# A change to a kernel

A Trainium2 kernel in raw Bass. Each change is traced through the code before it is run; then its result is given, and at the end why.

## The inputs

From the reference program:

~~~python
kernel_name = 'mk_conv_attn_hybrid_d4_conv_nhwc128_c0e06e'
~~~

The reference program's inputs, by name, type and shape:

~~~text
x: float32 [4, 64, 64, 128]
L0_conv_w_qkv: float32 [128, 384]
L0_conv_b_qkv: float32 [384]
L0_conv_w_dw: float32 [384, 1, 3, 3]
L0_conv_b_dw: float32 [384]
L0_conv_pconv_off_w: float32 [4, 32, 32, 3, 3]
L0_conv_w_off: float32 [4, 18, 128]
L0_conv_b_off: float32 [4, 18]
L0_conv_pconv_mask_w: float32 [32, 32, 3, 3]
L0_conv_w_mask: float32 [9, 128]
L0_conv_b_mask: float32 [9]
L0_conv_w_proj: float32 [128, 128]
L0_conv_b_proj: float32 [128]
L1_conv_w_qkv: float32 [128, 384]
L1_conv_w_out: float32 [128, 128]
L1_conv_b_out: float32 [128]
L1_conv_ln_scale: float32 [128]
L2_attn_Wq: float32 [128, 128]
L2_attn_bq: float32 [128]
L2_attn_Wk: float32 [128, 128]
L2_attn_bk: float32 [128]
L2_attn_Wv: float32 [128, 128]
L2_attn_bv: float32 [128]
L2_ffn_gate_w: float32 [64, 128]
L2_ffn_gate_b: float32 [64]
L2_ffn_weight1: float32 [64, 129, 512]
L2_ffn_weight2: float32 [64, 513, 128]
L3_attn_W: float32 [384, 128]
L3_attn_b: float32 [384]
L3_ffn_sigma: float32 [16]
L3_ffn_phi: float32 [4096, 16]
L3_ffn_M_u: float32 [4, 3, 128, 128]
L3_ffn_M_phi_plus: float32 [4, 16, 128, 128]
L3_ffn_M_phi_minus: float32 [4, 16, 128, 128]
L3_ffn_log_weights: float32 [4]
L3_ffn_gumbel: float32 [4]
~~~

## The kernel

This version passes the check below. Parts that the changes do not touch are left out, as marked.

~~~python
from contextlib import ExitStack
import numpy as np
import concourse.bass as bass
from concourse import mybir
F32 = mybir.dt.float32
F32R = mybir.dt.float32r
U32 = mybir.dt.uint32
I32 = mybir.dt.int32
ALU = mybir.AluOpType
ACT = mybir.ActivationFunctionType
AX = mybir.AxisListType.X
P = 128
BATCH, H, W, C = 4, 64, 64, 128
N = H * W
NT = N // P
GROUPS, HC, TAPS = 4, 32, 9
GT = GROUPS * TAPS
CORNERS = 4
TH = H + 1
REC = CORNERS * 2 * HC
PH = H + 2
NG = N // 512
OFFS = 2 * GT + TAPS
QUERY = GT + GT * CORNERS
META = QUERY + C
SIZES = 4
FILTERS, LAGS = 16, 3
CH = 64
FREQ = 64
def bcast(row, n):
    return row.unsqueeze(0).broadcast_to([n, row.shape[0]])
class Stage:
# ... lines 33 to 45 left out
    def sb(self, name, shape, dt=F32):
        return self.ctx.enter_context(self.nc.sbuf_tensor(f"{self.name}_{name}", shape, dt))
    def psum(self, name, shape):
        return self.ctx.enter_context(self.nc.psum_tensor(f"{self.name}_{name}", shape, F32))
    def sem(self, name):
        self.sems.append(self.nc.alloc_semaphore(f"{self.name}_{name}"))
        return self.sems[-1]
class Chain:
    def __init__(self, eng, sem, gate, base=0):
        self.eng, self.sem, self.gate, self.base, self.n = eng, sem, gate, base, 0
# ... lines 56 to 102 left out
def first_layers(nc, A, x, x_chan, records, meta, mid, out):
    AHEAD = 4
# ... lines 105 to 108 left out
    with ExitStack() as ctx:
        st = Stage(nc, ctx, "l01")
# ... lines 111 to 116 left out
        a_chan = area[:, R1:R1 + N]
        k_img, q_img = area[:, R1:R1 + N], area[:, R2:R2 + N]
        pads = [area[:, R3 + i * PH * PH:R3 + (i + 1) * PH * PH].rearrange("p (a b) -> p a b", b=PH) for i in range(3)]
# ... lines 120 to 131 left out
        wq_s = st.sb("wq", [P, 3 * C])
# ... lines 133 to 190 left out
        a_chan0 = rec[:, 2:4, :, :].rearrange("p r k d -> p (r k d)")[:, N:2 * N]
# ... lines 192 to 203 left out
        s_first = st.sem("first")
        s_edge0 = st.sem("edge0")
        s_edge1 = st.sem("edge1")
        a_x = st.sem("a_x")
        a_job = st.sem("a_job")
        a_act = st.sem("a_act")
# ... lines 210 to 217 left out
        a_dw = st.sem("a_dw")
        a_shift = st.sem("a_shift")
        a_form = st.sem("a_form")
        a_eff = st.sem("a_eff")
# ... lines 222 to 227 stand in the diff
        a_qst = st.sem("a_qst")
        a_mst = st.sem("a_mst")
        a_rec = st.sem("a_rec")
        a_dve = st.sem("a_dve")
        s_row = [st.sem(f"row{i}") for i in range(AHEAD)]
# ... lines 233 to 271 left out
        TOP, BOTTOM = (0, H // 2), (H // 2, H)
# ... lines 273 to 300 left out
        def acted(b):
            return b * PA + (VF if b else 0)
# ... lines 303 to 308 left out
        def after(jobs, kind, at=NG - 1):
# ... lines 310 to 315 left out
        FIRST = {kind: min(n for n, j in enumerate(lj) if j[0] == kind) for kind, _, _ in lj}
# ... lines 317 to 329 left out
        block = ctx.enter_context(nc.Block())
        SHIFTS = ((0, 0, H), (1, 0, H), (2, 0, H))
# ... lines 332 to 359 stand in the diff
                    if b == 2 and slot in (1, 2, 3):
                        keep(1, slot)
                    if slot == 17:
                        if b == 0:
                            for i, rows in enumerate((TOP, BOTTOM)):
# ... lines 365 to 367 left out
                        sp.wait_ge(a_dw, b * 3 + 1)
                        shift(sp, SHIFTS if b else SHIFTS_SP)
# ... lines 370 to 375 stand in the diff
                        sp.dma_start(meta[b:b + 1, t0:NT, :, 0:GT].rearrange("o t p m -> (o p) t m"), index[:, t0:NT, :]).then_inc(a_mst, 16)
                        sp.dma_start(meta[b:b + 1, t0:NT, :, GT:QUERY].rearrange("o t p m -> (o p) t m"), weight[:, t0:NT, :]).then_inc(a_mst, 16)
# ... lines 378 to 381 left out
            def keep(b, part, rows=(0, H)):
                half, dy = part // 2, part % 2
                kept = kv_t if b else kv_t0
                y0, y1 = rows
                for g in range(GROUPS):
                    x0 = 1 + HC * half
                    dst = cells_of(b)[g, 1 - dy + y0:1 - dy + y1, x0:x0 + HC, dy, :].rearrange("y x d -> x y d")
                    src = kept[HC * g:HC * g + HC, 2 * y0 + half:2 * y1:2, :, :].rearrange("p y a d -> p y (a d)")
                    sp.dma_start(dst, src).then_inc(a_rec, 16)
            def linear(b):
                for slot in range(LG):
                    if slot == 0:
                        for i in range(2):
                            sp.wait_ge(s_done[i], 16 * (NT // 2) * (b + 1))
                        if b + 2 < BATCH:
                            sp.wait_ge(a_act, acted(b + 3))
# ... lines 398 to 402 left out
                        sp.dma_start(w_s, A["l1_w_qkv"].rearrange("c (f d) -> c f d", d=C)).then_inc(l_x, 16)
                        sp.dma_start(wo_s, A["l1_w_out"]).then_inc(l_x, 16)
                        sp.dma_start(ls_s, bcast(A["l1_ln_scale"], P)).then_inc(l_x, 16)
                        sp.dma_start(bl_s, A["l1_b_out"].broadcast_to([P, C])).then_inc(l_x, 16)
# ... lines 407 to 413 left out
            first = points(0)
            next(first)
            for dst, src in ((gm_s, A["gmean"]), (bq_s, A["l0_b_qkv"]), (bd_s, A["l0_b_dw"])):
                sp.dma_start(dst[:, :], src).then_inc(s_first, 16)
            sp.dma_start(wd_s[:, :, :], A["l0_w_dw"].rearrange("(f p) k -> p f k", p=P)).then_inc(s_first, 16)
            for dst, src in ((id_s, A["ident"]), (cx_s, A["cx"]), (base_s, A["base"]), (cy_s, A["cy"]), (ct_s, A["ctile"])):
                sp.dma_start(dst[:, :], src).then_inc(s_const, 16)
            sp.dma_start(bo_s[:, 0:2 * GT], bcast(A["l0_b_off"], P)).then_inc(s_const, 16)
# ... lines 422 to 497 left out
        def _(pe):
            pe.wait_ge(s_first, FIRSTS)
            def points(b):
                done_act, done_offs, pj = acted(b), b * NG, plan(b)
                for slot in range(PG):
# ... lines 503 to 510 left out
                    if slot == 3:
                        pe.wait_ge(a_x, loaded(b))
# ... lines 513 to 519 left out
                    for n, (kind, at, own) in enumerate(pj):
# ... lines 521 to 523 left out
                        if n >= NB:
                            if pj[n - NB][0] == "offs":
                                pe.wait_ge(a_offs, done_offs + n - NB + 1 - taken(pj, n - NB + 1))
                            else:
                                pe.wait_ge(a_act, done_act + taken(pj, n - NB + 1))
                        elif b in (1, 2):
                            pe.wait_ge(a_offs, done_offs)
                        if kind == "qkv":
# ... lines 532 to 534 left out
                            last = pe.matmul(bank[:, :], wn_s[:, f * P:f * P + P], (a_chan if b else a_chan0)[:, g * 512:g * 512 + 512], start=True, stop=True)
                        if kind == "vf":
                            if at == 0:
                                pe.wait_ge(a_diag, TAPS)
                            pe.wait_ge(a_act, NG + at + 2)
                            for t in range(TAPS):
                                last = pe.matmul(bank[:, :], taps[t], window(2, at, t), start=t == 0, stop=t == TAPS - 1)
                        if kind == "qt":
                            if at == 0 and b == 0:
                                pe.wait_ge(a_qtop, 1)
                            if at == int(b == 0):
                                pe.wait_ge(a_dw, b * 3 + 1)
                            for t in range(4):
                                i = 4 * at + t
# ... lines 549 to 558 stand in the diff
                            last = pe.matmul(o, wc_s[:, :], q_img[:, at * 512:at * 512 + 512], start=False, stop=True)
                        if kind == "offs":
                            pe.wait_ge(a_act, done_act + taken(pj, after(pj, "offc", at)))
# ... lines 562 to 643 left out
        @block.scalar
        def _(act):
            def points(b):
                pj = plan(b)
                for slot in range(PG):
                    if slot == 4:
                        act.wait_ge(a_var, b + 1)
                        act.activation(sc[:, 2:3], sc[:, 4:5], ACT.Sqrt).then_inc(a_std, 1)
                    if slot == 8 and b == 0:
                        act.wait_ge(a_form, 1)
# ... lines 654 to 665 stand in the diff
                        act.activation(off[:, t0:NT, 2 * GT:OFFS], off[:, t0:NT, 2 * GT:OFFS], ACT.Sigmoid).then_inc(a_sig, 1)
                    for n, (kind, at, own) in enumerate(pj):
# ... lines 668 to 671 left out
                        if kind == "qkv":
# ... lines 673 to 675 left out
                            ins = act.activation(pads[f][:, 1 + 8 * g:9 + 8 * g, 1:1 + W], bank[:, :].rearrange("p (a b) -> p a b", b=W),
                                                 ACT.Identity, bias=bn_s[:, f:f + 1])
                        if kind == "qt":
                            if at == 0 and b == 0:
                                for t in range(AHEAD):
                                    act.activation(row[t][:, QUERY:META], bank[:, t * P:t * P + P], ACT.Copy, scale=-float(HC) ** -0.5)
# ... lines 682 to 691 left out
                        ins.then_inc(a_act, 1)
# ... lines 693 to 762 left out
        def _(dve):
            dve.wait_ge(s_first, FIRSTS)
            step_a = Chain(dve, a_dve, s_gate[2])
# ... lines 766 to 786 left out
            def filtered_whole(f, dst, rows=(0, H), t0=0, t1=TAPS):
                y0, y1 = rows
                to = dst.rearrange("p (a b) -> p a b", b=W)[:, y0:y1, :]
                for t in range(t0, t1):
                    win = pads[f][:, t // 3 + y0:t // 3 + y1, t % 3:t % 3 + W]
                    if t == 0:
                        step_a(dve.tensor_scalar(to, win, wd_s[:, f, 0:1], bd_s[:, f:f + 1], ALU.mult, ALU.add))
                    else:
                        step_a(dve.scalar_tensor_tensor(to, win, wd_s[:, f, t:t + 1], to, ALU.mult, ALU.add))
            def filtered(f, g, dst):
                acc = ps_c[:, :].rearrange("p (a b) -> p a b", b=W)
                to = dst[:, g * 512:g * 512 + 512].rearrange("p (a b) -> p a b", b=W)
# ... lines 799 to 801 left out
            def points(b):
# ... lines 803 to 811 left out
                def margin(y0, y1):
                    return dve.memset(pads[0][2 * HC:3 * HC, 1 + y0:1 + y1, W - 1], 0.0)
# ... lines 814 to 827 left out
                def located(part, t0, t1, work, rows, weights):
                    n, at = t1 - t0, slice(t0, t1)
                    py, px, level, above, y0, x0 = work
                    lower, upper = level, above
                    wgt = weights.rearrange("p t (k c) -> p t k c", c=CORNERS)
# ... lines 833 to 855 left out
                for slot in range(PG):
# ... lines 857 to 860 left out
                    if slot == 4:
                        scaling(step_a, a_std, a_nm, b)
                        dve.tensor_scalar(wn_s[:, :], wq_s[:, :], sc[:, 2:3], None, ALU.mult).then_inc(a_norm, 1)
                        for pad in pads:
                            dve.memset(pad[:, 0, :], 0.0)
                            dve.memset(pad[:, PH - 1, :], 0.0)
                            dve.memset(pad[:, 1:1 + H, 0], 0.0)
                            ins = dve.memset(pad[:, 1:1 + H, PH - 1], 0.0)
                        step_a(ins)
# ... lines 870 to 872 left out
                    if slot == 7 and b == 0:
                        dve.wait_ge(a_act, NG)
                        filtered_whole(1, k_img)
                        blocks_of(1)
                        dve.wait_ge(a_act, taken(pj, after(pj, "vf", NG // 2 - 1)))
                        blocks_of(2, TOP)
                        filtered_whole(2, v_img0, (VF * 8, H))
                        dve.wait_ge(a_act, taken(pj, after(pj, "qkv", (0, NG - 1))))
                        filtered_whole(0, q_img, TOP, 0, 7)
                        dve.wait_ge(a_act, taken(pj, after(pj, "vf", VF - 1)))
# ... lines 883 to 889 stand in the diff
                        for part in range(5):
                            located(part, 0, AHEAD, early[0:6], early[6], early_w)
                        dve.wait_ge(a_act, taken(pj, after(pj, "qt", 0)))
                        for t in range(AHEAD):
# ... lines 894 to 902 stand in the diff
                            if f == 0:
                                dve.wait_ge(a_act, acted(b) + min(NG, g + 2))
                            elif g == 0:
                                dve.wait_ge(a_act, acted(b) + (3 * NG if f == 1 else PA))
# ... lines 907 to 924 left out
                    if slot == 38:
                        dve.sem_inc(a_meta, 1)
                    yield
            def linear(b):
# ... lines 929 to 932 left out
                for slot in range(LG):
# ... lines 934 to 937 left out
                    if slot == 9:
# ... lines 939 to 941 left out
                        dve.tensor_copy(nmean, sc[:, 3:4].broadcast_to([P, P])).then_inc(l_nm, 1)
# ... lines 943 to 1016 left out
            first = points(0)
# ... lines 1018 to 1020 left out
            for t in range(TILES):
# ... lines 1022 to 1027 left out
                wgt = row[s][:, GT:QUERY]
# ... lines 1029 to 1066 left out
def gate_layer(nc, x, wq_t, wk, wv, bq, bk, bv, gate_t, gate_b, ident, toks, picks, pooled):
    with ExitStack() as ctx:
        st = Stage(nc, ctx, "l2a")
# ... lines 1070 to 1075 left out
        wq_s = st.sb("wq", [P, C])
# ... lines 1077 to 1095 left out
        shift = [st.sb(f"shift{i}", [P, NT]) for i in range(2)]
# ... lines 1097 to 1110 left out
        s_one = st.sem("one")
# ... lines 1112 to 1136 left out
        ROUND = {key: i + 1 for i, key in enumerate((("one", 0), ("one", 1), ("two", 0), ("one", 2), ("two", 1), ("one", 3), ("two", 2), ("two", 3)))}
        OWN = {("one", 0): 14, ("two", 2): 14, ("two", 3): 14}
        block = ctx.enter_context(nc.Block())
# ... lines 1140 to 1142 left out
        def _(sp):
            for dst, src in ((id_s, ident), (wq_s, wq_t), (wk_s, wk), (wv_s, wv), (gw_s, gate_t)):
                sp.dma_start(dst[:, :], src).then_inc(s_const, 16)
            for i, src in enumerate((bq, bk, bv)):
                sp.dma_start(b3_s[:, i:i + 1], src).then_inc(s_const, 16)
            for h in range(2):
                sp.dma_start(gb_s[EXPERTS * h:EXPERTS * h + EXPERTS, :], gate_b).then_inc(s_const, 16)
            for b in range(BATCH):
                for r in (slice(0, P // 2), slice(P // 2, P)):
                    sp.dma_start(toks[r, b, :, :], tiles(x, b)[r, :, :]).then_inc(s_x[b], 16)
            sp.wait_ge(s_pooled, BATCH)
# ... lines 1154 to 1343 left out
def expert_layer(nc, toks, pick, pooled, w1, b1, w2, b2, ident, out):
    with ExitStack() as ctx:
        st = Stage(nc, ctx, "l2b")
# ... lines 1347 to 1376 left out
        s_add = st.sem("add")
        s_out = st.sem("out")
        JOBS = NT // 2
        block = ctx.enter_context(nc.Block())
# ... lines 1381 to 1383 left out
        def _(sp):
            sp.dma_start(id_s[:, :], ident).then_inc(s_const, 16)
            sp.dma_start(b1_s[:, :], b1).then_inc(s_const, 16)
            sp.dma_start(b2_s[:, :], b2).then_inc(s_const, 16)
            for q in range(QUADS):
                r = q % RING
                if q >= RING:
                    sp.wait_ge(s_h, q - RING + 1)
                sp.dma_start(w1_s[r][:, :, :], w1[4 * q:4 * q + 4, 0:C, :].rearrange("e d h -> d e h")).then_inc(s_w1[r], 16)
                if q >= RING:
                    sp.wait_ge(s_o, q - RING + 1)
                sp.dma_start(w2_s[r][:, :, :, :].rearrange("p e k o -> p e (k o)"),
                             w2[4 * q:4 * q + 4, 0:HIDDEN, :].rearrange("e (p k) o -> p e (k o)", k=HCH)).then_inc(s_w2[r], 16)
            for b in range(BATCH):
                if b % 2 == 0:
                    sp.wait_ge(s_oc, QUADS)
                    sp.wait_ge(s_zero, 1)
                for j in range(4):
                    r = EXPERTS * (b % 2) + j
                    sp.dma_start(res[r:r + EXPERTS - 3:4, b, :], res_q[32 * j + b:32 * j + b + 1, :, :]).then_inc(s_res, 16)
            for pair in range(BATCH // 2):
                for part in range(4):
                    sp.wait_ge(s_add, pair * JOBS + (part + 1) * JOBS // 4)
                    t = slice(part * NT // 4, part * NT // 4 + NT // 4)
                    for h in range(2):
                        sp.dma_start(tiles(out, 2 * pair + h)[:, t, :], toks[:, 2 * pair + h, t, :]).then_inc(s_out, 16)
            sp.wait_ge(s_out, 16 * 4 * BATCH)
# ... lines 1411 to 1464 left out
        def _(act):
            for q in range(QUADS):
                act.wait_ge(s_h, q + 1)
                if q >= 2:
                    act.wait_ge(s_t, q - 1)
                act.activation(act_h[q % 2][:, :, :].rearrange("p k m -> p m k"), ps_h[q % 2][:, :].rearrange("p (m k) -> p m k", k=HCH),
                               ACT.Gelu).then_inc(s_gelu, 1)
        @block.gpsimd
        def _(pool):
            pool.memset(res[:, :, :], 0.0).then_inc(s_zero, 1)
        @block.vector
        def _(dve):
            dve.memset(pool_s[:, :, :], 0.0).then_inc(s_pad, 1)
            dve.wait_ge(s_pad, 1)
            dve.tensor_copy(pool_s[:, :, 0:BATCH], pooled[:, :, :].rearrange("p b e -> p e b")).then_inc(s_pad, 1)
            dve.wait_ge(s_const, 48)
            dve.tensor_copy(sel[:, :, :], id_s[0:EXPERTS, 0:EXPERTS].unsqueeze(2).broadcast_to([EXPERTS, EXPERTS, 32])).then_inc(s_pad, 1)
            def copy(q):
                dve.wait_ge(s_t, q + 1)
                if q >= 2:
                    dve.wait_ge(s_o, q - 1)
                dve.tensor_copy(act_t[q % 2][:, :, :].rearrange("p k m -> p (k m)"), ps_t[q % 2][:, :]).then_inc(s_tc, 1)
            def keep(q):
                dve.wait_ge(s_o, q + 1)
                dve.tensor_copy(res_q[:, q, :], ps_o[q % 2][:, :]).then_inc(s_oc, 1)
            for q in range(QUADS + 1):
                if q < QUADS:
                    copy(q)
                if q >= 1:
                    keep(q - 1)
            for pair in range(BATCH // 2):
                for g in range(JOBS):
                    n = pair * JOBS + g
# ... lines 1498 to 1516 stand in the diff
        s_in = st.sem("in")
        s_mat = [st.sem(f"mat{i}") for i in range(SIZES)]
# ... lines 1519 to 1524 left out
        block = ctx.enter_context(nc.Block())
        @block.sync
        def _(sp):
            for dst, src in ((z, bcast(log_weights, P)), (gu, bcast(gumbel, P)), (sg, bcast(sigma, P)), (cin, chunk_in)):
                sp.dma_start(dst[:, :], src).then_inc(s_in, 16)
# ... lines 1530 to 1537 stand in the diff
            act.wait_ge(s_z, 1)
            act.activation(soft[:, :], z[:, :], ACT.Exp, bias=peak[:, :], accum_out=total[:, :]).then_inc(s_exp, 1)
            for _ in range(2):
                act.activation(sg[:, :], sg[:, :], ACT.Sqrt).then_inc(s_root, 1)
                act.wait_ge(s_root, _ + 1)
        @block.vector
        def _(dve):
# ... lines 1545 to 1549 left out
            dve.sem_inc(s_z, 1)
# ... lines 1551 to 1556 left out
            for i in range(SIZES):
                step(dve.tensor_tensor(hard[:, i:i + 1], hard[:, i:i + 1], none[:, :], ALU.mult))
                step(dve.tensor_tensor(none[:, :], none[:, :], hard[:, i:i + 1], ALU.subtract))
            step(dve.tensor_tensor(wgt[:, :], hard[:, :], soft[:, :], ALU.subtract))
            step(dve.tensor_tensor(wgt[:, :], wgt[:, :], soft[:, :], ALU.add))
            step(dve.tensor_scalar(tile_mask[:, :], tin[:, 0, :], hard[:, 0:1], None, ALU.mult))
            step(dve.tensor_scalar(chunk_mask[:, :], cin[:, 0:1], hard[:, 0:1], None, ALU.mult))
            for i in range(1, SIZES):
# ... lines 1565 to 1581 stand in the diff
        toks = [st.sb(f"tok{i}", [P, NT, C]) for i in range(2)]
        chans = [st.sb(f"chan{i}", [P, 2 + N]) for i in range(2)]
        q_c = st.sb("q_c", [P, N])
# ... lines 1585 to 1593 left out
        xin = [st.sb(f"xin{i}", [P, PIECE]) for i in range(2)]
        xout = [st.sb(f"xout{i}", [P, PIECE]) for i in range(3)]
        fresh = k_t
# ... lines 1597 to 1602 stand in the diff
        bqk = st.sb("bqk", [P, 2])
        bv_s = st.sb("bv", [P, C])
        den = st.sb("den", [P, NT])
        lst = st.sb("lst", [P, NT, 6])
        lmv = st.sb("lmv", [P, NT, 2])
        lve = st.sb("lve", [P, NT])
        lrt = st.sb("lrt", [P, NT])
        lsc = st.sb("lsc", [P, NT])
# ... lines 1611 to 1616 stand in the diff
        s_v = st.sem("v")
        s_var = st.sem("var")
        s_std = st.sem("std")
        s_one = st.sem("one")
# ... lines 1621 to 1653 left out
        ROUND = {("one", 0): 1}
# ... lines 1655 to 1658 left out
        block = ctx.enter_context(nc.Block())
# ... lines 1660 to 1664 left out
        def _(sp):
            for dst, src in ((id_s, ident), (cs_s, causal), (bqk, b_qk)):
                sp.dma_start(dst[:, :], src).then_inc(s_const, 16)
            sp.dma_start(w_s[:, :, :], w_t.rearrange("c (f d) -> c f d", d=C)).then_inc(s_const, 16)
            sp.dma_start(bv_s[:, :], b_v.broadcast_to([P, C])).then_inc(s_const, 16)
# ... lines 1670 to 1672 left out
            def pieces(b, two):
                image = normal[b, :, :].rearrange("(c s) d -> c (s d)", s=CH)
                for i in two:
                    n = 1 + 4 * b + i
                    if n >= 2:
                        sp.wait_ge(s_job, AT["f", (n - 3) // 4, (n - 3) % 4 * 4 + 3] + 1 if n > 2 else AT["phi", 0, 1] + 1)
                    for h in range(2):
                        at = HALF * h + PIECE * i
                        sp.dma_start(xin[n % 2][CH * h:CH * h + CH, :], image[:, at:at + PIECE]).then_inc(s_in[n % 2], 16)
            load(0)
            load(1)
            for h in range(2):
                sp.dma_start(dx[CH * h:CH * h + CH, :], dft_x).then_inc(s_in[0], 16)
            sp.dma_start(xin[0][0:CH, :], phi).then_inc(s_in[0], 16)
            for b in range(BATCH):
                sp.wait_ge(s_two, b + 1)
                for r in HALVES:
                    sp.dma_start(tiles(normal, b)[r, :, :], unit[r, :, :]).then_inc(s_unitout, 16)
                sp.wait_ge(s_unitout, b * 32 + 32)
                pieces(b, (0, 1))
                sp.wait_ge(s_res, b + 1)
                for r in HALVES:
                    sp.dma_start(tiles(resid, b)[r, :, :], toks[b % 2][r, :, :]).then_inc(s_out, 16)
                if b + 2 < BATCH:
                    sp.wait_ge(s_out, b * 32 + 32)
                    load(b + 2)
# ... lines 1699 to 1704 stand in the diff
            pe.wait_ge(s_zero, 3)
            for n, (kind, b, g, _) in enumerate(jobs):
# ... lines 1707 to 1710 left out
                if g == 0:
                    if kind == "u":
                        pe.wait_ge(s_one, b + 1)
# ... lines 1714 to 1830 left out
        def _(dve):
# ... lines 1832 to 1844 left out
            def low(kind, b):
                src = q_c if kind == "q" else k_c
# ... lines 1847 to 1849 left out
            def joined(kind, b):
                src = q_c if kind == "q" else k_c
# ... lines 1852 to 1915 left out
def spectral_products(nc, x_hat, phi_hat, mats, ident, dft_phi, dft_in, dft_out, lag_in, y_raw, y_hat):
    with ExitStack() as ctx:
        st = Stage(nc, ctx, "l3p")
# ... lines 1919 to 1927 left out
        to = [st.sb(f"to{i}", [P, P]) for i in range(2)]
# ... lines 1929 to 1939 left out
        s_mat = st.sem("mat")
# ... lines 1941 to 1965 left out
        block = ctx.enter_context(nc.Block())
# ... lines 1967 to 2036 left out
        def _(pool):
            gate = s_gate[1]
            pool.memset(own[:, :, :, :], 0.0).then_inc(s_zero, 1)
            pool.wait_ge(s_mat, 2)
            pool.memset(xs[1], 0.0).then_inc(s_zero, 1)
            pool.wait_ge(s_const, CONSTS)
            pool.wait_ge(s_zero, 2)
            def body(t):
                if t.has(2):
                    if t.has(0):
                        hold(pool, s_psi, t.n + 1, gate)
                    f = four[t.side(2)][:, :, :]
                    pool.tensor_copy(f, fil[:, t.row(2), :].broadcast_to([P, 8, FILTERS])).then_inc(s_four, 1)
                    hold(pool, s_four, 2 * t.n + 5, gate)
                    pool.tensor_tensor(f, f, lag[:, :, :], ALU.mult).then_inc(s_four, 1)
            turns(pool, body)
# ... lines 2053 to 2184 left out
        def _(dve):
            gate = s_gate[4]
            dve.tensor_tensor(joint[:, 0:FILTERS, :], mats[:, 0, :, :], mats[:, 1, :, :], ALU.add).then_inc(s_mat, 1)
            dve.tensor_tensor(joint[:, FILTERS:2 * FILTERS, :], mats[:, 0, :, :], mats[:, 1, :, :], ALU.subtract).then_inc(s_mat, 1)
            for j in range(1, 8, 2):
                dve.wait_ge(s_turn, j + 1)
                dve.tensor_copy(ms[:, 4 * j:4 * j + 4, :].rearrange("p i d -> p (i d)"), ps[j // 2 % 3][:, 1, :]).then_inc(s_msd, 1)
            def keep(t, q):
                hold(dve, s_fill, SETS * t.n + q + 1, gate)
                for h in range(2):
                    x = 8 * q + 4 * h + 2
                    dve.tensor_copy(mix[t.side(0)][:, x:x + 2, :, :].rearrange("p x c e -> p (x c e)"),
                                    ps[(2 * q + h) % 3][:, 1, :]).then_inc(s_setd, 1)
            def image(t, half):
                hold(dve, s_xt, 2 * t.n + half + 1, gate)
                dve.tensor_copy(xs[t.side(0)][:, :, :, 4 * half:4 * half + 4].rearrange("p a m (b r) -> p b a m r", b=2),
                                ps_m[:, :].rearrange("p (b a m r) -> p b a m r", b=2, a=2, r=2)).then_inc(s_xc, 1)
            def body(t):
                if t.has(1):
                    hold(dve, s_psi, t.n + 2, gate)
                    dve.tensor_copy(psi[t.side(1)][:, :], ps_m[:, 0:P]).then_inc(s_psic, 1)
                if t.has(0):
                    for q in range(SETS):
                        keep(t, q)
                        if q in (3, 5):
                            image(t, q // 2 - 1)
            turns(dve, body)
def spectral_return(nc, y_hat, dft_y, chunk_mask, resid, out):
    with ExitStack() as ctx:
        st = Stage(nc, ctx, "l3r")
        PIECES = 4
# ... lines 2216 to 2226 left out
        s_add = st.sem("add")
        s_out = [st.sem(f"out{i}") for i in range(RING)]
        block = ctx.enter_context(nc.Block())
        def at(n):
            piece = n % PIECES
# ... lines 2232 to 2235 left out
        def _(sp):
            sp.dma_start(dy[:, :], dft_y).then_inc(s_const, 16)
            for n in range(JOBS):
                pair, cols = at(n)
                r = n % RING
                if n >= RING:
                    sp.wait_ge(s_out[r], 16)
                for h in range(2):
                    image = y_hat[2 * pair + h:2 * pair + h + 1, :, :, :, :].rearrange("b a w s d -> (b a w) (s d)")
                    sp.dma_start(yin[r][h][:, :], image[:, cols]).then_inc(s_in[r], 16)
                sp.dma_start(tok[r][:, :], chunks(resid, pair)[:, cols]).then_inc(s_in[r], 16)
        @block.tensor
        def _(pe):
            pe.wait_ge(s_const, 16)
            for n in range(JOBS):
                r = n % RING
                pe.wait_ge(s_in[r], 48 * (n // RING + 1))
                for g in range(NX):
                    m = n * NX + g
                    if m >= 8:
                        pe.wait_ge(s_add, m - 7)
                    for h in range(2):
                        mm = pe.matmul(ps[m % 8][CH * h:CH * h + CH, :], dy[:, :], yin[r][h][:, g * 512:g * 512 + 512], start=True, stop=True)
                    mm.then_inc(s_job, 1)
        @block.vector
        def _(dve):
            for m in range(JOBS * NX):
                dve.wait_ge(s_job, m + 1)
                t = tok[m // NX % RING][:, m % NX * 512:m % NX * 512 + 512]
                dve.scalar_tensor_tensor(t, ps[m % 8][:, :], chunk_mask[:, :], t, ALU.mult, ALU.add).then_inc(s_add, 1)
        @block.scalar
        def _(act):
            for n in range(JOBS):
                pair, cols = at(n)
                act.wait_ge(s_add, (n + 1) * NX)
                act.dma_start(chunks(out, pair)[:, cols], tok[n % RING][:, :]).then_inc(s_out[n % RING], 16)
            for r in range(RING):
                act.wait_ge(s_out[r], 16 * (1 + int(r + RING < JOBS)))
def host_constants():
    p = np.arange(P)
    ident = np.eye(P, dtype=np.float32)
# ... lines 2277 to 2279 left out
    by = ((k // 3 - 1)[None, :] * dil[:, None]).reshape(-1)
# ... lines 2281 to 2294 left out
    dft_x = np.concatenate([item0(cos, one), item0(-sin, alt)], 1)[:CH]
# ... lines 2296 to 2303 left out
    first, last = slice(0, CH // 2), slice(CH // 2, CH)
# ... lines 2305 to 2318 left out
    causal = p[:, None] <= p[None, :]
    tile_in = np.broadcast_to(np.arange(NT)[None, :] < (NT >> np.arange(SIZES))[:, None], (P, SIZES, NT))
    chunk_in = p[:, None] % CH < (CH >> np.arange(SIZES))[None, :]
# ... lines 2322 to 2324 left out
def l0_arrays(i):
    a = {n: np.asarray(i["L0_conv_" + n]) for n in ("w_qkv", "b_qkv", "w_dw", "b_dw", "pconv_off_w", "w_off", "b_off", "pconv_mask_w", "w_mask", "b_mask", "w_proj", "b_proj")}
    x_chan = np.asarray(i["x"]).reshape(BATCH, N, C).transpose(0, 2, 1)
    return dict(
        x_chan=x_chan, l0_w_qkv=a["w_qkv"], l0_b_qkv=a["b_qkv"].reshape(3, P).T, l0_w_dw=a["w_dw"].reshape(3 * C, TAPS), l0_b_dw=a["b_dw"].reshape(3, P).T,
# ... lines 2330 to 2348 left out
def layer2(nc, x, out, A):
    with ExitStack() as ctx:
        st = Stage(nc, ctx, "l2")
# ... lines 2352 to 2354 left out
        gate_layer(nc, x, A["l2_wq_t"], A["l2_wk"], A["l2_wv"], A["l2_bq"], A["l2_bk"], A["l2_bv"], A["l2_gate_t"], A["l2_gate_b"],
                   A["ident"], toks, picks, pooled)
        expert_layer(nc, toks, picks, pooled, A["l2_w1"], A["l2_b1"], A["l2_w2"], A["l2_b2"], A["ident"], out)
def l3_arrays(i):
    a = {n: np.asarray(i["L3_" + n]) for n in ("attn_W", "attn_b", "ffn_sigma", "ffn_phi", "ffn_M_u", "ffn_M_phi_plus", "ffn_M_phi_minus",
                                               "ffn_log_weights", "ffn_gumbel")}
    return dict(
        l3_w_t=a["attn_W"].T, l3_b_qk=a["attn_b"][:2 * C].reshape(2, C).T, l3_b_v=a["attn_b"][2 * C:].reshape(1, C),
        l3_sigma=a["ffn_sigma"], l3_phi=a["ffn_phi"].reshape(CH, CH * FILTERS),
        l3_m_u=a["ffn_M_u"], l3_m_plus=a["ffn_M_phi_plus"], l3_m_minus=a["ffn_M_phi_minus"],
        l3_log_weights=a["ffn_log_weights"], l3_gumbel=a["ffn_gumbel"])
def layer3(nc, x, out, A):
    resid = nc.dram_tensor("l3_resid", (BATCH, N, C), F32).ap()
    normal = nc.dram_tensor("l3_normal", (BATCH, N, C), F32).ap()
    phi_hat = nc.dram_tensor("l3_phi_hat", (2, FREQ, CH, FILTERS), F32).ap()
    x_hat = nc.dram_tensor("l3_x_hat", (BATCH, 2, FREQ, CH, C), F32).ap()
    y_raw = nc.dram_tensor("l3_y_raw", (FREQ, 4, P, C), F32).ap()
    y_hat = nc.dram_tensor("l3_y_hat", (BATCH, 2, FREQ, CH, C), F32).ap()
# ... lines 2373 to 2385 stand in the diff
def build(nc, A, out):
    x1, x2, x3 = (nc.dram_tensor(f"x{i}", (BATCH, N, C), F32).ap() for i in (1, 2, 3))
    layers01(nc, A["x"], x1, x2, A)
    layer2(nc, x2, x3, A)
    layer3(nc, x3, out, A)
def kernel(**inputs):
# ... lines 2392 to 2397 left out
    A = {n: nc.dram_tensor(n, a.shape, mybir.dt.from_np(a.dtype), kind="ExternalInput").ap() for n, a in arrays.items()}
    out = nc.dram_tensor("out", (BATCH, N, C), F32, kind="ExternalOutput").ap()
    build(nc, A, out)
    r = run_bass_kernel_spmd(nc, [arrays], core_ids=[0])
    return r.results[0]["out"].reshape(BATCH, H, W, C)
~~~

## The check

Each version is built for the chip and then run in the instruction-level simulator with its race detector on. The run must end, and the outputs must be finite and agree with the reference within bounds. A version can fail by a data race, a semaphore race, a deadlock, NaN or inf, wrong values, a read of memory that it has not written, or a refusal by the build. The simulator fills memory that was never written with NaN and refuses most reads of bytes that still belong to an earlier tile.

## Change 1, to the kernel above

~~~diff
--- before.py
+++ after.py
@@ -222,6 +222,7 @@
         a_blk = st.sem("a_blk")
         a_diag = st.sem("a_diag")
         a_qtop = st.sem("a_qtop")
+        a_top = st.sem("a_top")
         a_point = st.sem("a_point")
         a_sig = st.sem("a_sig")
         a_meta = st.sem("a_meta")
@@ -332,28 +333,30 @@
         Y = H // 2 - 1
         SHIFTS_TOP = ((0, 0, Y), (1, 0, Y), (2, 0, Y))
         SHIFTS_ACT, SHIFTS_SP = ((0, Y, H), (2, Y, H - Y // 2)), ((1, Y, H), (2, H - Y // 2, H))
-        def shift(eng, pieces):
+        def shift(eng, pieces, landed=a_shift):
             image = q_img[0:HC, :].rearrange("p (a b) -> p a b", b=W)
             for j, y0, y1 in pieces:
                 lost = max(0, j - 1)
-                eng.dma_start(pads[0][HC * j:HC * j + HC, 1 + y0:1 + y1, 1 - j + lost:1 - j + W], image[:, y0:y1, lost:W]).then_inc(a_shift, 16)
+                eng.dma_start(pads[0][HC * j:HC * j + HC, 1 + y0:1 + y1, 1 - j + lost:1 - j + W], image[:, y0:y1, lost:W]).then_inc(landed, 16)
         def window(f, g, t):
             return pads[f][:, 8 * g + t // 3:8 * g + t // 3 + 8, t % 3:t % 3 + W]
         @block.sync
         def _(sp):
             def batch(dram, b):
                 return dram[b:b + 1, :, :].rearrange("o (t p) c -> (o p) t c", p=P)
+            def image_of(b):
+                for r in (slice(0, P // 2), slice(P // 2, P)):
+                    sp.dma_start((a_chan if b else a_chan0)[r, :], x_chan[b, r, :]).then_inc(a_x, 16)
+                sp.dma_start(wq_s[:, :], A["l0_w_qkv"]).then_inc(a_x, 16)
             def points(b):
                 for slot in range(PG):
-                    if slot == 0:
-                        if b in (1, 2):
+                    if slot == 0 and b != 1:
+                        if b == 2:
                             sp.wait_ge(a_act, acted(b))
                             sp.wait_ge(a_blk, turned_in(b - 1))
                         if b >= 3:
                             sp.wait_ge(l_fin, b - 2)
-                        for r in (slice(0, P // 2), slice(P // 2, P)):
-                            sp.dma_start((a_chan if b else a_chan0)[r, :], x_chan[b, r, :]).then_inc(a_x, 16)
-                        sp.dma_start(wq_s[:, :], A["l0_w_qkv"]).then_inc(a_x, 16)
+                        image_of(b)
                         if b == 0:
                             sp.dma_start(wt_s, A["l0_pconv_off"]).then_inc(a_x, 16)
                             sp.dma_start(wt_m, A["l0_pconv_mask"]).then_inc(a_x, 16)
@@ -370,6 +373,10 @@
                     if slot == 24:
                         sp.wait_ge(a_act, acted(b) + taken(plan(b), after(plan(b), "qt")))
                         sp.dma_start(meta[b:b + 1, :, :, QUERY:META].rearrange("o t p m -> (o p) t m"), qry).then_inc(a_qst, 16)
+                    if slot == 38 and b == 0:
+                        sp.wait_ge(a_act, acted(1))
+                        sp.wait_ge(s_row[AHEAD - 1], 16)
+                        image_of(1)
                     if slot == 39:
                         sp.wait_ge(a_meta, b + 1)
                         t0 = 0 if b else AHEAD
@@ -549,10 +556,10 @@
                                 last = pe.transpose(bank[:, t * P:t * P + P], q_img[:, i * P:i * P + P], id_s[:, :])
                         if kind == "offc":
                             if at == 0 and b == 0:
-                                pe.wait_ge(a_shift, 48)
+                                pe.wait_ge(a_top, 48)
                                 pe.wait_ge(a_eff, 1)
                             if at == int(b == 0):
-                                pe.wait_ge(a_shift, b * 48 + 112)
+                                pe.wait_ge(a_shift, b * 48 + 64)
                             o = bank[0:OFFS, :]
                             for dy in range(3):
                                 pe.matmul(o, we_s[:, dy, :], pads[0][0:3 * HC, 8 * at + dy:8 * at + dy + 8, 0:W], start=dy == 0, stop=False)
@@ -654,12 +661,12 @@
                         act.activation(we_s[:, :, :].rearrange("p d k -> p (d k)"), effect, ACT.Copy).then_inc(a_eff, 1)
                     if slot == 15 and b == 0:
                         act.wait_ge(a_qtop, 1)
-                        shift(act, SHIFTS_TOP)
+                        shift(act, SHIFTS_TOP, a_top)
                     if slot == 18 and b == 0:
+                        act.wait_ge(a_dw, 1)
+                        shift(act, SHIFTS_ACT)
                         act.wait_ge(a_point, 1)
                         act.activation(off[:, 0:AHEAD, 2 * GT:OFFS], off[:, 0:AHEAD, 2 * GT:OFFS], ACT.Sigmoid).then_inc(a_sig, 1)
-                        act.wait_ge(a_dw, 1)
-                        shift(act, SHIFTS_ACT)
                     if slot == 36:
                         t0 = 0 if b else AHEAD
                         act.wait_ge(a_point, signed(b, NT))
@@ -883,7 +890,9 @@
                         blocks_of(2, BOTTOM)
                         filtered_whole(0, q_img, TOP, 7, TAPS)
                         margin(0, Y).then_inc(a_qtop, 1)
-                        filtered_whole(0, q_img, BOTTOM, 0, 4)
+                        filtered_whole(0, q_img, BOTTOM)
+                        step_a(margin(Y, H))
+                        dve.sem_inc(a_dw, 3)
                         dve.wait_ge(s_const, CONSTS)
                         shifts(0)
                         dve.wait_ge(a_offs, 1)
@@ -894,9 +903,6 @@
                             dve.tensor_copy(row[t][:, GT:QUERY], early_w[:, t, :])
                             step_a(dve.tensor_copy(row[t][:, 0:GT].bitcast(U32), early[6].bitcast(U32)[:, t, :]))
                             dve.sem_inc(s_row[t], 16)
-                        filtered_whole(0, q_img, BOTTOM, 4, TAPS)
-                        step_a(margin(Y, H))
-                        dve.sem_inc(a_dw, 3)
                     for f, slots in ((0, range(9, 17)), (1, range(18, 26)), (2, (30, 31, 32, 33, 39, 40, 41, 42))):
                         if b and slot in slots:
                             g = slots.index(slot)
@@ -1498,19 +1504,16 @@
                     dve.wait_ge(s_job, n + 1)
                     sums = toks[:, 2 * pair:2 * pair + 2, 2 * g:2 * g + 2, :]
                     dve.tensor_tensor(sums, sums, ps[n % 4][:, :].rearrange("p (t b c) -> p b t c", t=2, b=2), ALU.add).then_inc(s_add, 1)
-def choose_candidate(nc, log_weights, gumbel, sigma, m_plus, m_minus, m_u, tile_in, chunk_in, mats, mats_u, tile_mask, chunk_mask):
+def choose_candidate(nc, log_weights, gumbel, sigma, m_u, tile_in, chunk_in, wgt, sg, mats_u, tile_mask, chunk_mask):
     with ExitStack() as ctx:
         st = Stage(nc, ctx, "l3c")
         z = st.sb("z", [P, SIZES])
         gu = st.sb("gu", [P, SIZES])
         soft = st.sb("soft", [P, SIZES])
         hard = st.sb("hard", [P, SIZES])
-        wgt = st.sb("wgt", [P, SIZES])
         none = st.sb("none", [P, 1])
         peak = st.sb("peak", [P, 1])
         total = st.sb("total", [P, 1])
-        sg = st.sb("sg", [P, FILTERS])
-        mp = st.sb("mp", [P, 2, SIZES, FILTERS, C])
         mu = st.sb("mu", [P, SIZES, LAGS, C])
         tin = st.sb("tin", [P, SIZES, NT])
         cin = st.sb("cin", [P, SIZES])
@@ -1530,8 +1533,6 @@
             sp.dma_start(tin[:, :, :], tile_in).then_inc(s_in, 16)
             for i in range(SIZES):
                 sp.dma_start(mu[:, i, :, :], m_u[i].rearrange("k d e -> d k e")).then_inc(s_mat[i], 16)
-                for s, m in enumerate((m_plus, m_minus)):
-                    sp.dma_start(mp[:, s, i, :, :], m[i].rearrange("k d e -> d k e")).then_inc(s_mat[i], 16)
             sp.wait_ge(s_end, 1)
         @block.scalar
         def _(act):
@@ -1565,17 +1566,14 @@
                 step(dve.scalar_tensor_tensor(tile_mask[:, :], tin[:, i, :], hard[:, i:i + 1], tile_mask[:, :], ALU.mult, ALU.add))
                 step(dve.scalar_tensor_tensor(chunk_mask[:, :], cin[:, i:i + 1], hard[:, i:i + 1], chunk_mask[:, :], ALU.mult, ALU.add))
             for i in range(SIZES):
-                dve.wait_ge(s_mat[i], 3 * 16)
-                for dst, src in ((mats[:, 0, :, :], mp[:, 0, i, :, :]), (mats[:, 1, :, :], mp[:, 1, i, :, :]), (mats_u[:, :, :], mu[:, i, :, :])):
-                    if i == 0:
-                        step(dve.tensor_scalar(dst, src, wgt[:, 0:1], None, ALU.mult))
-                    else:
-                        step(dve.scalar_tensor_tensor(dst, src, wgt[:, i:i + 1], dst, ALU.mult, ALU.add))
+                dve.wait_ge(s_mat[i], 16)
+                if i == 0:
+                    step(dve.tensor_scalar(mats_u[:, :, :], mu[:, 0, :, :], wgt[:, 0:1], None, ALU.mult))
+                else:
+                    step(dve.scalar_tensor_tensor(mats_u[:, :, :], mu[:, i, :, :], wgt[:, i:i + 1], mats_u[:, :, :], ALU.mult, ALU.add))
             dve.wait_ge(s_root, 2)
-            for s in range(2):
-                step(dve.tensor_tensor(mats[:, s, :, :], mats[:, s, :, :], sg[:, :].unsqueeze(2).broadcast_to([P, FILTERS, C]), ALU.mult))
             dve.sem_inc(s_end, 1)
-def causal_attention_layer(nc, x, w_t, b_qk, b_v, causal, ident, tile_mask, mats_u, resid, normal, phi, dft_x, phi_hat, x_hat):
+def causal_attention_layer(nc, x, w_t, b_qk, b_v, causal, ident, tile_mask, mats_u, m_plus, m_minus, wgt, sg, mats, resid, normal, phi, dft_x, phi_hat, x_hat):
     V1 = C + 1
     with ExitStack() as ctx:
         st = Stage(nc, ctx, "l3a")
@@ -1597,6 +1595,8 @@
         unit = k_c[:, :].rearrange("p (t c) -> p t c", c=C)
         scr = att[:, :, :].rearrange("p t k -> p (t k)")
         part = st.sb("part", [P, 4, C])
+        KS = 2
+        piece = [st.sb(f"piece{i}", [P, KS, C]) for i in range(2)]
         id_s = st.sb("id", [P, P])
         cs_s = st.sb("cs", [P, P])
         w_s = st.sb("w", [P, 3, C])
@@ -1611,6 +1611,9 @@
         ps = [st.psum(f"ps{i}", [P, 512]) for i in range(8)]
         s_const = st.sem("const")
         s_zero = st.sem("zero")
+        s_first = st.sem("first")
+        s_piece = [st.sem(f"piece{i}") for i in range(2)]
+        s_mixed = st.sem("mixed")
         s_x = [st.sem(f"x{i}") for i in range(2)]
         s_job = st.sem("job")
         s_act = st.sem("act")
@@ -1699,6 +1702,35 @@
                 pieces(b, (2, 3))
             sp.wait_ge(s_out, BATCH * 32)
             sp.wait_ge(s_unitout, BATCH * 32)
+        @block.gpsimd
+        def _(pool):
+            PARTS = [(sign, k) for sign in range(2) for k in range(0, FILTERS, KS)]
+            pieces = [(i, sign, k) for i in range(1, SIZES) for sign, k in PARTS]
+            def source(i, sign, k0, k1):
+                return (m_plus, m_minus)[sign][i, k0:k1, :, :].rearrange("k d e -> d k e")
+            def fetch(n):
+                i, sign, k = pieces[n]
+                pool.dma_start(piece[n % 2][:, :, :], source(i, sign, k, k + KS)).then_inc(s_piece[n % 2], 16)
+            pool.wait_ge(s_one, 1)
+            for sign in range(2):
+                pool.dma_start(mats[:, sign, :, :], source(0, sign, 0, FILTERS)).then_inc(s_first, 16)
+            fetch(0)
+            pool.wait_ge(s_first, 32)
+            for sign in range(2):
+                pool.tensor_scalar(mats[:, sign, :, :], mats[:, sign, :, :], wgt[:, 0:1], None, ALU.mult).then_inc(s_mixed, 1)
+            for n, (i, sign, k) in enumerate(pieces):
+                pool.wait_ge(s_mixed, 2 + 2 * n)
+                if n + 1 < len(pieces):
+                    fetch(n + 1)
+                pool.wait_ge(s_piece[n % 2], 16 * (n // 2 + 1))
+                here, to = piece[n % 2][:, :, :], mats[:, sign, k:k + KS, :]
+                pool.tensor_scalar(here, here, wgt[:, i:i + 1], None, ALU.mult).then_inc(s_mixed, 1)
+                pool.wait_ge(s_mixed, 3 + 2 * n)
+                pool.tensor_tensor(to, to, here, ALU.add).then_inc(s_mixed, 1)
+            pool.wait_ge(s_mixed, 2 + 2 * len(pieces))
+            for sign in range(2):
+                pool.tensor_tensor(mats[:, sign, :, :], mats[:, sign, :, :], sg[:, :].unsqueeze(2).broadcast_to([P, FILTERS, C]), ALU.mult).then_inc(s_mixed, 1)
+            pool.wait_ge(s_mixed, 4 + 2 * len(pieces))
         @block.tensor
         def _(pe):
             pe.wait_ge(s_const, 5 * 16)
@@ -2373,13 +2405,15 @@
     with ExitStack() as ctx:
         st = Stage(nc, ctx, "l3")
         mats = st.sb("mats", [P, 2, FILTERS, C])
+        wgt = st.sb("wgt", [P, SIZES])
+        sg = st.sb("sg", [P, FILTERS])
         mats_u = st.sb("mats_u", [P, LAGS, C])
         tile_mask = st.sb("tile_mask", [P, NT])
         chunk_mask = st.sb("chunk_mask", [P, 1])
-        choose_candidate(nc, A["l3_log_weights"], A["l3_gumbel"], A["l3_sigma"], A["l3_m_plus"], A["l3_m_minus"], A["l3_m_u"],
-                         A["tile_in"], A["chunk_in"], mats, mats_u, tile_mask, chunk_mask)
+        choose_candidate(nc, A["l3_log_weights"], A["l3_gumbel"], A["l3_sigma"], A["l3_m_u"],
+                         A["tile_in"], A["chunk_in"], wgt, sg, mats_u, tile_mask, chunk_mask)
         causal_attention_layer(nc, x, A["l3_w_t"], A["l3_b_qk"], A["l3_b_v"], A["causal"], A["ident"], tile_mask,
-                               mats_u, resid, normal, A["l3_phi"], A["dft_x"], phi_hat.rearrange("a w s k -> (a w) (s k)"),
+                               mats_u, A["l3_m_plus"], A["l3_m_minus"], wgt, sg, mats, resid, normal, A["l3_phi"], A["dft_x"], phi_hat.rearrange("a w s k -> (a w) (s k)"),
                                x_hat.rearrange("b a w s d -> b (a w) (s d)"))
         spectral_products(nc, x_hat, phi_hat, mats, A["ident"], A["dft_phi"], A["dft_in"], A["dft_out"], A["lag_in"], y_raw, y_hat)
         spectral_return(nc, y_hat, A["dft_y"], chunk_mask, resid, out)
~~~

### Trace

1. Hunks in order.
- New semaphore `a_top`.
- `shift` takes `landed`. SP gains `image_of`, which writes `a_chan`/`a_chan0` and `wq_s` and increments `a_x`. The load for b=1 moves from slot 0 of batch 1 to slot 38 of batch 0, behind `a_act` and `s_row[3]`.
- PE `offc`: `a_top` 48, and `a_shift` `b*48+64`.
- ACT: the top shifts go to `a_top`. In slot 18 the `a_dw` wait and shifts move ahead of `a_point` and the sigmoid.
- DVE: `filtered_whole(0, q_img, BOTTOM)` is whole, and the margin and `a_dw` come before the early `located` work.
- `choose_candidate`: `mp` and `mats` go; `wgt` and `sg` become arguments.
- `causal_attention_layer`: `piece` tiles, `s_first`, `s_piece`, `s_mixed`, and a gpsimd program that builds `mats`.
- `layer3`: `wgt` and `sg` are allocated outside, and the call arguments change.

2. Shift counts. For b=0, `SHIFTS_TOP` has 3 pieces, so `a_top` reaches 48. `SHIFTS_ACT` has 2 and `SHIFTS_SP` has 2, so `a_shift` reaches 64. Each later batch adds 3 pieces from SP, 48. The waits are 64 (b=0, at=1), 112 (b=1), 160 and 208, all full totals. Could batch 1's shifts fill the count of 64? They need `a_dw >= 4`, from DVE work on batch 1 that waits `a_act` at `acted(1)+...`, past every ACT job of batch 0. Those jobs include the offc at=1 evacuation, whose matmul passed the wait for 64. The old first wait, `a_shift` 48, could have mixed top and bottom pieces once `a_dw` comes early; the separate semaphore removes that. Any further wait on `a_shift` would stand in unprinted lines and is not judged.

3. Bytes of the shifts against the filter. Y=31. The top shifts write pad rows 1 to 31. The bottom filter reads windows from row 32 (y0=32, tap row 0) to 65. Disjoint. After the filter, `step_a(margin(Y, H))` writes rows 32 to 64, column 63, partitions 64-95. The j=2 shift writes columns 0 to 62, so the margin survives. The bottom shifts start only after `dve.sem_inc(a_dw, 3)`, which follows the waited margin. PE's offc at=0 reads pad rows 0 to 9, all covered by `a_top`. Closed.

4. Does the DVE move create a cycle? The bottom filter needs only the batch 0 qkv activations, already awaited by `after(pj, "qkv", (0, NG - 1))`. So `a_dw` needs nothing from PE's offs work. ACT in slot 18 waits `a_dw`, then `a_point`; the early point work needs `a_offs >= 1`. That needs offc 0, hence `a_top` from ACT slot 15 and `a_eff` from slot 8, both before slot 18. ACT previously waited `a_point` at the same spot, so its jobs before slot 18 already sufficed for it. No cycle.

5. What else does an earlier `a_dw` release? PE may transpose q pieces at>=1 and run offc at>=1 while DVE works in `early`. Could the bottom shifts overwrite `early`? Formerly taps 4 to 8 read `pads[0]` and accumulated into `q_img` after the early work, so `early` lies in neither the pad data nor the q bottom that those taps use. ACT's later query copies write places whose definitions are not printed; `qry` against `early` cannot be settled there. `qry` is likely outside R1, though this is not proven.

6. Early image load. SP at slot 38 writes `area[:, R1:R1+N]`, which is also `k_img`. Its batch 0 users are the filter and `blocks_of(1)` on DVE. The old wait `a_blk >= turned_in(0)` is gone for b=1. Is the ordering still there? `s_row[3]` gets 16 only after `step_a(dve.tensor_copy(row[3]...))` completes, later than `blocks_of(1)` and `blocks_of(2, BOTTOM)` on the same DVE queue, which the Trainium skill's PSUM page calls strict FIFO. Many chained `step_a` instructions and `a_act` waits stand between. The same wait covers `early` if it lives in R1. Matmul readers in batch 0 use `a_chan0`, not this region.

7. The load also comes before SP's `a_meta >= 1` wait, which used to precede it. Only a batch 0 scratch of `located` in R1 beyond tile 3 would suffer. Its definition is left out; in later batches R1 holds the live k image, which makes such a placement unlikely. `wq_s` is read by DVE's norm multiply, and all qkv activations counted in `acted(1)` follow it. PE has passed `loaded(0)` by then, so batch 1's 48 on `a_x` cannot satisfy a pending batch 0 wait that gates those jobs. Nothing ACT, PE or DVE must do for `acted(1)` and `s_row[3]` is seen to need SP slot 39. Batch 2 still waits `acted(2)` and `a_blk`. `s_row[3] >= 16` is met first by DVE; later row fills come after use of that first row.

8. `choose_candidate`. One DMA per `s_mat[i]` remains, and the wait is 16. `mats_u` gets `tensor_scalar` at i=0, then adds with chained steps. `sg` is rooted twice by ACT; DVE waits `s_root` 2 and only then raises `s_end`, on which SP ends. `wgt` is finished by steps before it. Both now live in the `layer3` context, so the tiles survive into the attention stage. Nobody reads `mats` before attention.

9. Pool program. `pieces` has 3*16 = 48... recomputed: `range(0, 16, 2)` gives 8 per sign, PARTS is 16, times sizes 1 to 3 is 48. `s_first` is awaited at 32, the full total of two DMAs, as the DMA page requires. The two multiplies bring `s_mixed` to 2.
- n=0: wait 2; fetch(1) into `piece[1]`; `s_piece[0]` 16; multiply gives 3; wait 3; add gives 4.
- n=1: wait 4, so piece 0 is free; fetch(2) into `piece[0]`; `s_piece[1]` 16.
- n=24: wait 50; fetch(25); `s_piece[0]` at 16*13, the 13th fill of buffer 0.
- n=47: wait 96; no fetch; `s_piece[1]` at 384, its 24th fill; the add gives 98.
The end waits are 98 = 2+96, then 100 after the two sigma multiplies. Each piece semaphore has one DMA in flight. The GPSIMD page warns that Pool instructions are not a barrier between cores; every dependence here has its wait anyway.

10. Legality and values. Pool operands are all SBUF: `mats`, `piece`, `wgt`, `sg`. The scalar is a [P, 1] fp32. `source` gives [d, k, e] = [128, 2, 128] and [128, 16, 128], matching the tiles, with 512-byte runs; descriptors number 2048 for the large load, about 128 per engine. The sum wgt_i * m_i, then times `sg`, is the old formula. `mats` is next read in `spectral_products`, after this block ends, where the final `s_mixed` wait holds Pool.

11. Names and space. `pieces` in Pool is local, and SP's `pieces` function is local to SP. Tiles and semaphores share the label `piece{i}`; whether an unprinted Pool program exists in this block is left out. The attention stage grows by 2 KiB plus 80 bytes; its total cannot be formed. Pool's `s_one >= 1` is a monotone count that PE also waits on, so there is no theft.

12. Weighing. Counts, buffers and cycles close. The riskiest new access is SP's early write of `a_chan` over `k_img`, closed by `sp.wait_ge(s_row[AHEAD - 1], 16)` behind DVE's in-order `blocks_of` work, with a residue in unprinted scratch placements. A pass is the expected result.

Verdict before the run: it passes the check (chance of passing: 80 in 100).

### Result

The version passed the check.

## Why change 1 passed

A near version failed with a semaphore race:

~~~text
SemaphoreRace: PE (I-3274) waits for semaphore $117 l01_a_shift >= 48, which can be met by Activation (I-5633) (incremented it to 16), Activation (I-5634) (incremented it to 32), Activation (I-5635) (incremented it to 48) and also by Activation (I-5635) (incremented it to 48), SP (I-117) (incremented it to 64), SP (I-118) (incremented it to 80): on hardware the wait may pass after either.
~~~

From that version to this one:

~~~diff
--- before.py
+++ after.py
@@ -223,4 +223,5 @@
         a_diag = st.sem("a_diag")
         a_qtop = st.sem("a_qtop")
+        a_top = st.sem("a_top")
         a_point = st.sem("a_point")
         a_sig = st.sem("a_sig")
@@ -333,9 +334,9 @@
         SHIFTS_TOP = ((0, 0, Y), (1, 0, Y), (2, 0, Y))
         SHIFTS_ACT, SHIFTS_SP = ((0, Y, H), (2, Y, H - Y // 2)), ((1, Y, H), (2, H - Y // 2, H))
-        def shift(eng, pieces):
+        def shift(eng, pieces, landed=a_shift):
             image = q_img[0:HC, :].rearrange("p (a b) -> p a b", b=W)
             for j, y0, y1 in pieces:
                 lost = max(0, j - 1)
-                eng.dma_start(pads[0][HC * j:HC * j + HC, 1 + y0:1 + y1, 1 - j + lost:1 - j + W], image[:, y0:y1, lost:W]).then_inc(a_shift, 16)
+                eng.dma_start(pads[0][HC * j:HC * j + HC, 1 + y0:1 + y1, 1 - j + lost:1 - j + W], image[:, y0:y1, lost:W]).then_inc(landed, 16)
         def window(f, g, t):
             return pads[f][:, 8 * g + t // 3:8 * g + t // 3 + 8, t % 3:t % 3 + W]
@@ -556,8 +557,8 @@
                         if kind == "offc":
                             if at == 0 and b == 0:
-                                pe.wait_ge(a_shift, 48)
+                                pe.wait_ge(a_top, 48)
                                 pe.wait_ge(a_eff, 1)
                             if at == int(b == 0):
-                                pe.wait_ge(a_shift, b * 48 + 112)
+                                pe.wait_ge(a_shift, b * 48 + 64)
                             o = bank[0:OFFS, :]
                             for dy in range(3):
@@ -661,10 +662,10 @@
                     if slot == 15 and b == 0:
                         act.wait_ge(a_qtop, 1)
-                        shift(act, SHIFTS_TOP)
+                        shift(act, SHIFTS_TOP, a_top)
                     if slot == 18 and b == 0:
+                        act.wait_ge(a_dw, 1)
+                        shift(act, SHIFTS_ACT)
                         act.wait_ge(a_point, 1)
                         act.activation(off[:, 0:AHEAD, 2 * GT:OFFS], off[:, 0:AHEAD, 2 * GT:OFFS], ACT.Sigmoid).then_inc(a_sig, 1)
-                        act.wait_ge(a_dw, 1)
-                        shift(act, SHIFTS_ACT)
                     if slot == 36:
                         t0 = 0 if b else AHEAD
~~~

The riskiest point is PE's first `offc` job. It may read the top rows of `pads[0]` only after ACT's three `SHIFTS_TOP` DMAs have landed in them.

The change moves `dve.sem_inc(a_dw, 3)` ahead of `dve.wait_ge(a_offs, 1)`. Before, `a_dw` rose only after that wait. It needed offset results, so PE had already passed `pe.wait_ge(a_shift, 48)`. That order protected the single semaphore. Now SP's bottom shifts, which stand behind `sp.wait_ge(a_dw, b * 3 + 1)`, can run while PE still waits, as the message shows.

The near version kept one semaphore. Its message says `l01_a_shift >= 48` can be met by Activation I-5633 to I-5635, with SP I-117 and I-118 taking the count to 64 and 80. Increments of unfinished top copies can so be replaced by bottom ones.

Here the top copies raise `a_top` and PE waits `pe.wait_ge(a_top, 48)`, exactly 3 × 16. `a_shift` keeps 2 ACT and 2 SP copies, 64, matching `b * 48 + 64`. Batch 1's copies need later DVE work, so each wait is a full total.

The rule comes from the message. The Trainium skill's DMA page agrees: DMAs in flight on one semaphore can fill each other's count.

The trace in hindsight. The forecast was right. Step 2 decided it: it counted 48 on `a_top` and 64 on `a_shift`, and named the old wait's fault, "could have mixed top and bottom pieces once `a_dw` comes early", which is what the near version's message reports.

Step 3's "all covered by `a_top`" is loose about who writes the rows: of rows 0 to 9 the shifts write only 1 to 9, since they start at `1 + y0`. Row 0 comes from `dve.memset(pad[:, 0, :], 0.0)`.

Steps 5 and 7 rested on guesses about unprinted placements (`qry`, `early`, `located` scratch), and step 11 left the space total and any other Pool program open. The pass settles these for the simulator and the build only; a chip was not run.

To carry over. When a producer's signal is moved ahead of a wait that had kept later DMAs out, recheck every partial-count wait on a semaphore those DMAs share. Where the later DMAs are then ordered neither after such a wait nor after the increments it counts, give the group awaited early its own semaphore and recount the totals on both.
